# A change to a kernel

A Trainium2 kernel in raw Bass. Each change is traced through the code before it is run; then its result is given, and at the end why.

## The inputs

The reference program's inputs, by name, type and shape:

~~~text
x: float32 [2, 512, 128]
ctx_768: float32 [2, 154, 96]
g_xattn: float32 [1]
g_ffn: float32 [1]
L0_xattn_Wq: float32 [128, 128]
L0_xattn_bq: float32 [128]
L0_xattn_Wk: float32 [96, 128]
L0_xattn_bk: float32 [128]
L0_xattn_Wv: float32 [96, 128]
L0_xattn_bv: float32 [128]
L0_xattn_Wo: float32 [128, 128]
L0_xattn_bo: float32 [128]
L0_ffn_gate_w: float32 [128, 8]
L0_ffn_w1: float32 [8, 128, 512]
L0_ffn_b1: float32 [8, 512]
L0_ffn_w2: float32 [8, 512, 128]
L0_ffn_b2: float32 [8, 128]
~~~

## The kernel

This version passes the check below. Parts that the changes do not touch are left out, as marked.

~~~python
from contextlib import ExitStack
import concourse.bass as bass
from concourse import mybir
F32 = mybir.dt.float32
BF16 = mybir.dt.bfloat16
I32 = mybir.dt.int32
ALU = mybir.AluOpType
ACT = mybir.ActivationFunctionType
AX = mybir.AxisListType
P = 128
NB, NQ, C = 2, 512, 128
NK, CK = 154, 96
H, D = 16, 8
T = NB * NQ // P
TB = NQ // P
KL = NK - P
G, J = 4, 4
PR = H // 2
M = G // 2
RB = 3
E, FF = 8, 512
FC = FF // P
NBLK = T + E - 1
CE = C + E
ROW = 2 * C + E
NPT = 6
STK = 96
NC = 6
DV = D + 1
CK1 = CK + 1
U, UT = 4, 2
UQ = UT * P
WARM = (13, 14)
AHEAD = 8
CH = (J + 1) * G
SCALE = float(D) ** -0.5
CLAMP = 1e4
LIMIT = 0.95 * CLAMP / SCALE
GD, GA, GP = 14, 4, 4
EPS = 1e-5
# ... lines 41 to 47 left out
    def put(when, *step):
        at.setdefault(when, []).append(step)
# ... lines 50 to 82 left out
PLAN = {
# ... lines 84 to 88 left out
WIDE = ("ctxT", "xT", "v", "fold0", "fold1", "kT", "qT", "shift")
RING = ("k", "k2", "q", "kLT", "max", "turn", "back", "check", "out")
class Wide:
    def __init__(self, place, before):
        self.place, self.before, self.turn = place, before, None
def fillings(steps):
    last, count, open_, of = [0, 0], 0, None, {}
    held = [0, 0]
    def new():
        place = min((n for n in range(2) if open_ is None or n != open_[0].place), key=lambda n: held[n])
        return Wide(place, last[place])
# ... lines 100 to 119 left out
def program(nc, a, out):
    ctx = ExitStack()
    with ctx:
        def sb(name, shape, dt=F32):
            return ctx.enter_context(nc.sbuf_tensor(name, shape, dt))
        def sem(name):
            return ctx.enter_context(nc.semaphore(name))
# ... lines 127 to 136 left out
        b1r = sb("b1_rows", [E * FC, P]); b2 = sb("b2", [P, E, C])
        zf = sb("zeros_f", [P, P]); zb = sb("zeros_b", [P, P], BF16)
        idf = sb("ident_f", [P, P]); idb = sb("ident_b", [P, P], BF16)
# ... lines 140 to 143 left out
        one8 = sb("ones8", [P, E]); earlier = sb("earlier", [P, E])
        hi128 = sb("multiples_of_128", [P, NBLK + 1])
        tri = sb("before", [P, P], BF16); ones = sb("ones", [P, P], BF16)
# ... lines 147 to 168 left out
        rows = nc.dram_tensor("rows", (T * P, ROW), F32, kind="Internal").ap()
# ... lines 170 to 174 left out
        nbk = sb("blocks_gt", [P, E, T]); nb = sb("blocks", [P, E])
        base = sb("first_block", [P, E]); end = sb("block_end", [P, E])
        sl = sb("slot_of_expert", [P, T, E]); slot = sb("slot", [P, T])
        ge = sb("block_ge", [P, T, NBLK + 1]); hs = sb("block_number", [P, T]); lo = sb("slot_in_block", [P, T])
        olo = sb("slot_one_hot", [P, T, P], BF16); rhs = sb("block_one_hot", [P, T, 3, NBLK], BF16)
        tokf = sb("slot_token", [P, NBLK]); gi = sb("gather_index", [P, NBLK], I32)
        sif = sb("scatter_f", [P, NBLK]); si = sb("scatter_index", [P, NBLK], I32)
        bge = sb("block_past", [P, NBLK, E]); bef = sb("block_expert_f", [P, NBLK])
        be = sb("block_expert", [P, NBLK], I32); ub = sb("blocks_used", [P, 1], I32)
        b1 = sb("b1_T", [P, E * FC]); xgT = sb("gathered_T", [P, 2, P])
# ... lines 185 to 189 left out
        flat = pt[:].rearrange("p n c q -> p n (c q)")
# ... lines 191 to 197 left out
        ring = [ctx.enter_context(nc.psum_tensor(f"ring{i}", [P, 512], F32)) for i in range(RB)]
        pa = [ctx.enter_context(nc.psum_tensor(f"wide{i}", [P, 1024], F32)) for i in range(2)]
        pv = ctx.enter_context(nc.psum_tensor("pv", [P, 512], F32))
# ... lines 201 to 218 left out
        ring_full = sem("ring_full"); ring_free = sem("ring_free")
# ... lines 220 to 224 left out
        oh_ready = sem("oh_ready"); rank_ps = sem("rank_ps"); olo_ready = sem("olo_ready"); inv_ps = sem("inv_ps")
        index_ready = sem("index_ready"); expert_ready = sem("expert_ready")
# ... lines 227 to 229 left out
        b1_ps = sem("b1_ps"); b1_ready = sem("b1_ready"); gathered = [sem(f"gathered{i}") for i in range(NBLK)]
# ... lines 231 to 245 left out
        odd_known = freed[at_ring[("check", U - 1, 0)]]
        def wide_of(u, g):
            return turn_of[(2 * (J + 1) * (M * u + g) + 2 * J + 1) // 4]
        def blocks_used(eng):
            eng.wait_ge(expert_ready, 2)
            return eng.value_load(ub[0:1, 0:1], min_val=T, max_val=NBLK)
        def for_block(eng, used, i, work):
            if i < T:
                work(i)
            elif i < NBLK:
                with eng.If(used > i):
                    work(i)
        block = ctx.enter_context(nc.Block())
        def main_slots(b, at, n, step):
            o = ks[:, b * PR:(b + 1) * PR].rearrange("p r a m -> p (r a m)").rearrange("p (r m) -> p r m", m=2 * P)
            return [o[:, :, (P + D) * par + 16 * at:(P + D) * par + 16 * at + 16 * step * (n - 1) + 16].rearrange(
                "p r (c m) -> p r c m", m=16)[:, :, ::step, 0:D] for par in range(2)]
        def left_slots(at, n, step):
            return ksL[:, :, 16 * at:16 * at + 16 * step * (n - 1) + 16].rearrange("p g (c m) -> p g c m", m=16)[:, :, ::step, :]
# ... lines 265 to 291 left out
            def rows_of(n):
                for u in range(U):
                    sp.wait_ge(weight_ready, U * n + u + 1)
                    sp.dma_start(rv[:, UT * u:UT * u + UT, :], row[:, UT * u:UT * u + UT, :]).then_inc(rows_out, 16)
# ... lines 296 to 301 left out
        def _(act):
# ... lines 303 to 309 left out
            def exponentials(s):
                u = s[1]
                act.wait_ge(ld_ready, U * s[2] + u + 1)
                act.wait_ge(rstd2_ready, U * s[2] + u + 1)
                for t in range(UT * u, UT * u + UT):
                    last = nc.scalar.activation(le[:, t, :], ld[:, t, :], ACT.Exp, scale=rstd2[:, t:t + 1])
                last.then_inc(le_ready, 1)
            for s in steps:
# ... lines 318 to 410 left out
                elif kind == "pv":
                    act.wait_ge(pv_full, pvs + 1)
                    if pvs >= 2:
                        act.wait_ge(ring_full, at_ring[("turn", (pvs - 2) // M, (pvs - 2) % M)] + 1)
                    nc.scalar.activation(oT[:, pvs % 2, :], pv[:, 0:UQ], ACT.Copy).then_inc(oT_ready, 1)
                    pvs += 1
                if s == ("q", 1, 0):
                    act.wait_ge(gates_in, 32)
                    nc.scalar.activation(tg[:], gates[:], ACT.Tanh).then_inc(gates_ready, 1)
            act.wait_ge(ring_free, odd_known)
            with act.If(act.value_load(odd[0:1, 0:1], min_val=0, max_val=P * P) > 0):
                for b in range(NB):
                    with act.Fori(0, H) as h:
                        act.wait_ge(gp_pe, h * GP + (b * H * GP + 1))
                        nc.scalar.activation(gqk, pa[1][0:D, 0:NQ + NK], ACT.Copy).then_inc(gp_act, 1)
                        act.wait_ge(gp_dve, h * GD + (b * H * GD + 10))
                        nc.scalar.activation(gs, gs, ACT.Exp).then_inc(gp_act, 1)
                        act.wait_ge(gp_pe, h * GP + (b * H * GP + 3))
                        nc.scalar.activation(gpT[:, 0:NQ], pa[1][:, 0:NQ], ACT.Copy).then_inc(gp_act, 1)
                        nc.scalar.activation(gpT[0:KL, NQ:], pa[1][0:KL, NQ:], ACT.Copy).then_inc(gp_act, 1)
                for s in again:
                    if s[0] == "norm":
                        exponentials(s)
            act.wait_ge(act_warm, 1)
            nc.scalar.activation(warm[:, 1:2], warm[:, 0:1], ACT.Gelu).then_inc(act_warm, 1)
            def copy_turned(i):
                act.wait_ge(xgT_ps, i + 1)
                if i >= 2:
                    act.wait_ge(h_ps, i - 1)
                nc.scalar.activation(xgT[:, i % 2], turned[i % 2][:, 0:P], ACT.Copy).then_inc(xgT_ready, 1)
            def gelu(i):
                act.wait_ge(hb_ready, i + 1)
                if i >= 2:
                    act.wait_ge(y_ps, i - 1)
                nc.scalar.activation(hT[:, i % 2], hb[:, i % 2], ACT.Gelu).then_inc(hidden_ready, 1)
            used = blocks_used(act)
            copy_turned(0)
            copy_turned(1)
            for i in range(NBLK):
# ... lines 450 to 452 left out
        def _(pool):
# ... lines 454 to 470 left out
            def inverse_std(b):
                ts = slice(b * TB, (b + 1) * TB)
                pool.wait_ge(aggr, TB * (b + 1))
                nc.gpsimd.tensor_scalar(ve[:, ts], mv[:, ts, 1], EPS, None, ALU.add).then_inc(pl, 1)
                pool.wait_ge(pl, b + 1)
                pool.wait_ge(cleared_half, 1)
                nc.gpsimd.tensor_tensor(rstd[:, ts], ve[:, ts], mhalf[:, ts], ALU.pow).then_inc(rstd_ready, 1)
                pool.wait_ge(rstd_ready, b + 1)
                nc.gpsimd.tensor_tensor(std[:, ts], ve[:, ts], rstd[:, ts], ALU.mult).then_inc(std_ready, 1)
            inverse_std(0)
            nc.gpsimd.memset(qs[:, 0:UT, :, NC:, :], 0.0).then_inc(cleared_qs, 1)
# ... lines 482 to 491 left out
            for part in range(2):
                for j in range(J):
                    at = STK + H * part + j
                    o = ksL[:].rearrange("p (b g) m -> p b (g m)", b=NB)[:, :, at:at + (P + J) * (G - 1) + 1:P + J]
                    nc.gpsimd.tensor_copy(o, lmask[:, j:j + 1].unsqueeze(1).to_broadcast([P, NB, G])).then_inc(ones_ready, 1)
            pool.wait_ge(k0_ready, 4)
            pool.wait_ge(cleared_ks, 1)
# ... lines 499 to 503 left out
            for par in range(2):
                pool.wait_ge(k1_step, 2)
                nc.gpsimd.tensor_tensor(rest[:, :, par, :], src[:, :, par, :], main_slots(1, 2, 1, 1)[par][:, :, 0, :],
                                        ALU.subtract).then_inc(k1_rest, 1)
            for par in range(2):
                pool.wait_ge(k1_rest, 2)
                nc.gpsimd.tensor_copy(main_slots(1, 1, 2, 4)[par], rest[:, :, par:par + 1, :].to_broadcast([P, PR, 2, D])
                                      ).then_inc(k1_step, 1)
            for par in range(2):
                pool.wait_ge(k1_step, 4)
                nc.gpsimd.tensor_tensor(main_slots(1, 0, 1, 1)[par][:, :, 0, :], rest[:, :, par, :],
                                        main_slots(1, 1, 1, 1)[par][:, :, 0, :], ALU.subtract).then_inc(ks_ready[1], 1)
            nc.gpsimd.memset(v[:].rearrange("p b h m -> p (b h m)"), 0.0).then_inc(cleared_v, 1)
            nc.gpsimd.memset(vL[:].rearrange("p b h m -> p (b h m)"), 0.0).then_inc(cleared_v, 1)
# ... lines 518 to 533 left out
            pool.wait_ge(gw_mean, 1)
            nc.gpsimd.tensor_tensor(wq[:, C:], gw[:], gwm[:], ALU.subtract).then_inc(gwc_ready, 1)
            pool.wait_ge(gates_ready, 1)
            pool.wait_ge(bo_in, 16)
            pool.wait_ge(wide_full, fills[("fold0", 0, 0)][0].turn)
            nc.gpsimd.tensor_scalar(bias[:, 3, :], bias[:, 3, :], tg[:, 0:1], None, ALU.mult).then_inc(xb_ready, 1)
            pool.wait_ge(xb_ready, 1)
            for b in range(NB):
                pool.wait_ge(x_in[b], 16)
                nc.gpsimd.tensor_tensor(xb[:, b * TB:(b + 1) * TB, 0:C], x[:, b * TB:(b + 1) * TB, :],
                                        bias[:, 3:4, :].to_broadcast([P, TB, C]), ALU.add).then_inc(xb_ready, 1)
            nc.gpsimd.iota(iota_i[:], [[1, P]], base=0, channel_multiplier=0).then_inc(iotas, 1)
            nc.gpsimd.iota(ip_i[:], [[0, 1]], base=0, channel_multiplier=1).then_inc(iotas, 1)
            nc.gpsimd.memset(ones[:], 1.0).then_inc(iotas, 1)
            nc.gpsimd.memset(one8[:], 1.0).then_inc(iotas, 1)
            pool.wait_ge(iotas, 4)
            nc.gpsimd.tensor_copy(io[:], iota_i[:]).then_inc(consts2, 1)
            nc.gpsimd.tensor_copy(iob[:], iota_i[:]).then_inc(consts2, 1)
            nc.gpsimd.memset(base[:, 0:1], 0.0).then_inc(consts2, 1)
            nc.gpsimd.tensor_copy(ip[:], ip_i[:]).then_inc(consts2, 1)
            nc.gpsimd.affine_select(out=tri[:], in_=ones[:], compare_op=ALU.is_gt, fill=0.0, base=0,
                                    pattern=[[1, P]], channel_multiplier=-1).then_inc(consts2, 1)
            pool.wait_ge(consts2, 5)
            nc.gpsimd.tensor_scalar(earlier[:], io[:, 0:E], -0.5 / E, 0.5, ALU.mult, ALU.add).then_inc(consts2, 1)
            nc.gpsimd.tensor_scalar(hi128[:], io[:, 0:NBLK + 1], float(P), None, ALU.mult).then_inc(consts2, 1)
            def inverse_std2(u, n):
                ts = slice(UT * u, UT * u + UT)
                pool.wait_ge(aggr2, UT * (U * n + u + 1))
                nc.gpsimd.tensor_scalar(ve2[:, ts], mv2[:, ts, 1], EPS, None, ALU.add).then_inc(pl, 1)
                pool.wait_ge(pl, NB + U * n + u + 1)
                nc.gpsimd.tensor_tensor(rstd2[:, ts], ve2[:, ts], mhalf[:, ts], ALU.pow).then_inc(rstd2_ready, 1)
            pool.wait_ge(wide_free, fills[("fold1", 0, 0)][0].turn)
            pool.wait_ge(gates_ready, 1)
            nc.gpsimd.tensor_scalar(bog[:], bog[:], tg[:, 0:1], None, ALU.mult).then_inc(bog_ready, 1)
            pool.wait_ge(std_ready, 1)
            nc.gpsimd.tensor_tensor(xl[:, 0:TB, :], xl[:, 0:TB, :], std[:, 0:TB].unsqueeze(2).to_broadcast([P, TB, E]),
                                    ALU.mult).then_inc(xl_scaled, 1)
            pool.wait_ge(xl_scaled, 1)
            pool.wait_ge(bog_ready, 1)
            for u in range(U):
                ts = slice(UT * u, UT * u + UT)
                if u >= TB // UT:
                    pool.wait_ge(xl_ready, u - TB // UT + 1)
                nc.gpsimd.tensor_tensor(xb[:, ts, C:], xl[:, ts, :], bog[:].unsqueeze(1).to_broadcast([P, UT, E]),
                                        ALU.add).then_inc(xbl_ready, 1)
            for u in range(U):
                inverse_std2(u, 0)
            pool.wait_ge(ring_free, odd_known)
            with pool.If(pool.value_load(odd[0:1, 0:1], min_val=0, max_val=P * P) > 0):
                for u in range(U):
                    inverse_std2(u, 1)
                pool.wait_ge(oh_ready, 2 * U)
                pool.wait_ge(rows_out, 2 * 16 * U)
            ov = out.rearrange("b q c -> (b q) c")
            pool.wait_ge(rows_out, 16 * U)
            pool.wait_ge(index_ready, 1)
            def gather(i):
                nc.gpsimd.indirect_dma_start(xg[:, i, :], None, rows[:],
                                             bass.IndirectOffsetOnAxis(ap=gi[:, i:i + 1], axis=0)).then_inc(gathered[i], 16)
            def scatter(i):
                pool.wait_ge(yo_ready, i + 1)
                nc.gpsimd.indirect_dma_start(ov, bass.IndirectOffsetOnAxis(ap=si[:, i:i + 1], axis=0),
                                             yo[:, i % 4, :], None, bounds_check=T * P - 1,
                                             oob_is_err=False).then_inc(scattered[i % 4], 16)
            for i in range(AHEAD):
                gather(i)
            used = blocks_used(pool)
            pool.wait_ge(index_ready, 2)
            for i in range(NBLK):
                for_block(pool, used, i, scatter)
# ... lines 604 to 607 left out
        def _(dve):
            chain = {"sem": dv, "count": 0}
            def link(ins):
                chain["count"] += 1
                ins.then_inc(chain["sem"], 1)
                dve.wait_ge(chain["sem"], chain["count"])
            def statistics(b):
                dve.wait_ge(x_in[b], 16)
                for t in range(b * TB, (b + 1) * TB):
                    last = nc.vector.bn_stats(st[:, t, :], x[:, t, :])
                link(last)
                for t in range(b * TB, (b + 1) * TB):
                    nc.vector.bn_aggr(mv[:, t, :], st[:, t, :]).then_inc(aggr, 1)
            def normalise(b):
                dve.wait_ge(rstd_ready, b + 1)
                for t in range(b * TB, (b + 1) * TB):
                    nc.vector.tensor_scalar(xn[:, t, :], x[:, t, :], mv[:, t, 0:1], rstd[:, t:t + 1],
                                            ALU.subtract, ALU.mult).then_inc(xn_ready, 1)
            nc.vector.memset(ks[:].rearrange("p n a m -> p (n a m)").bitcast(F32), 0.0).then_inc(cleared_ks, 1)
            dve.wait_ge(cleared_ks, 1)
# ... lines 628 to 637 left out
            def step(s):
# ... lines 639 to 647 left out
                if kind == "k":
# ... lines 649 to 651 left out
                    for par in range(2):
                        last = nc.vector.tensor_tensor(rest[:, :, par, :], src[:, :, par, :],
                                                       main_slots(0, 2, 1, 1)[par][:, :, 0, :], ALU.subtract)
                    last.then_inc(ring_free, 1)
                    dve.wait_ge(ring_free, freed[r])
                    for par in range(2):
                        last = nc.vector.tensor_copy(main_slots(0, 1, 2, 4)[par],
                                                     rest[:, :, par:par + 1, :].to_broadcast([P, PR, 2, D]))
                    link(last)
                    for par in range(2):
                        nc.vector.tensor_tensor(main_slots(0, 0, 1, 1)[par][:, :, 0, :], rest[:, :, par, :],
                                                main_slots(0, 1, 1, 1)[par][:, :, 0, :], ALU.subtract).then_inc(ks_ready[0], 1)
                elif kind == "k2":
                    dve.wait_ge(k0_ready, 4)
# ... lines 666 to 718 left out
                elif kind == "max":
                    t, part = UT * u + n // 5, n % 5
                    dve.wait_ge(ring_full, r + 1)
                    if part < 4:
                        nc.vector.tensor_reduce(mm[:, t, 4 * part:4 * part + 4],
                                                bank[:].rearrange("p (h k) -> p h k", k=P), AX.X,
                                                ALU.max).then_inc(ring_free, 1)
                    else:
                        nc.vector.tensor_reduce(ml[:, t, :], bank[:].rearrange("p (h k) -> p h k", k=32)[:, :, 0:KL],
                                                AX.X, ALU.max).then_inc(ring_free, 1)
                    if n == 5 * UT - 1:
                        ts = slice(UT * u, UT * u + UT)
                        dve.wait_ge(ring_free, freed[r])
                        dve.wait_ge(cleared_ms, 1)
                        link(nc.vector.tensor_tensor(mx[:, ts, :], mm[:, ts, :], ml[:, ts, :], ALU.max))
                        link(nc.vector.tensor_scalar(ms[:, ts, STK:STK + H], mx[:, ts, :], -1.0, None, ALU.mult))
                        nc.vector.scalar_tensor_tensor(ms[:, ts, STK + H:P], mx[:, ts, :], -1.0,
                                                       ms[:, ts, STK:STK + H], ALU.mult, ALU.subtract).then_inc(shift_ready, 1)
                        if u == U - 1:
                            mxf = mx[:].rearrange("p t h -> p (t h)")
# ... lines 739 to 742 left out
                elif kind == "turn":
# ... lines 744 to 748 left out
                    nc.vector.tensor_tensor(
                        ot[:, u % 2, :, 64 * n:64 * n + 64].rearrange("p t (h d) -> p t h d", d=D),
                        got.rearrange("p (t h) m -> p t h m", t=UT)[:, :, :, 0:D],
                        rc.rearrange("p (t h) -> p t h", t=UT).unsqueeze(3).to_broadcast([P, UT, 2 * J, D]),
                        ALU.mult).then_inc(ring_free, 1)
                elif kind == "tally":
                    link(nc.vector.scalar_tensor_tensor(fine[:], rcs[:], 2.0, fine[:], ALU.is_le, ALU.mult))
                    with nc.allow_low_precision("whole numbers up to 128"):
                        nc.vector.tensor_reduce(finec[:], fine[:], AX.X, ALU.add).then_inc(tally_ready, 1)
                elif kind == "check":
                    dve.wait_ge(ring_full, r + 1)
                    nc.vector.tensor_scalar(odd[:], bank[:, 0:1], -1.0, float(P * P), ALU.mult, ALU.add).then_inc(ring_free, 1)
                elif kind == "back":
                    dve.wait_ge(ring_full, r + 1)
                    nc.vector.tensor_copy(onT[:, u % 2], bank[:, 0:UQ]).then_inc(ring_free, 1)
                elif kind == "out":
                    dve.wait_ge(ring_full, r + 1)
                    dve.wait_ge(xb_ready, 3)
                    dve.wait_ge(xbl_ready, u + 1)
                    dve.wait_ge(consts2, 7)
                    ts = slice(UT * u, UT * u + UT)
                    nc.vector.scalar_tensor_tensor(row[:, ts, C:], bank[:, 0:UT * CE].rearrange("p (t c) -> p t c", c=CE),
                                                   tg[:, 0:1], xb[:, ts, :], ALU.mult, ALU.add).then_inc(x2_ready, 1)
                    dve.wait_ge(x2_ready, U * n + u + 1)
                    link(nc.vector.tensor_reduce(lmax[:, ts], logits[:, ts, :], AX.X, ALU.max))
                    for t in range(UT * u, UT * u + UT):
# ... lines 775 to 778 left out
                    nc.vector.tensor_tensor(oh[:, ts, :], eq[:, ts, :], em[:, ts].unsqueeze(2).to_broadcast([P, UT, E]),
                                            ALU.is_equal).then_inc(oh_ready, 1)
                    nc.vector.tensor_tensor(ld[:, ts, :], logits[:, ts, :], lmax[:, ts].unsqueeze(2).to_broadcast([P, UT, E]),
                                            ALU.subtract).then_inc(ld_ready, 1)
                    for t in range(UT * u, UT * u + UT):
                        last = nc.vector.bn_stats(st2[:, t, :], x2[:, t, :])
                    link(last)
                    for t in range(UT * u, UT * u + UT):
                        nc.vector.bn_aggr(mv2[:, t, :], st2[:, t, :]).then_inc(aggr2, 1)
                elif kind == "norm":
                    dve.wait_ge(rstd2_ready, U * n + u + 1)
                    for t in range(UT * u, UT * u + UT):
                        nc.vector.tensor_scalar(xn2[:, t, :], x2[:, t, :], mv2[:, t, 0:1], rstd2[:, t:t + 1],
                                                ALU.subtract, ALU.mult).then_inc(xn2_ready, 1)
                    ts = slice(UT * u, UT * u + UT)
                    dve.wait_ge(xn2_ready, UT * (U * n + u + 1))
                    dve.wait_ge(le_ready, U * n + u + 1)
                    link(nc.vector.tensor_reduce(ls[:, ts], le[:, ts, :], AX.X, ALU.add))
                    link(nc.vector.reciprocal(lr[:, ts], ls[:, ts]))
                    nc.vector.tensor_scalar(row[:, ts, 2 * C], lr[:, ts], tg[:, 1:2], None, ALU.mult).then_inc(weight_ready, 1)
            for s in steps:
                step(s)
            dve.wait_ge(bk_in, 16)
            dve.wait_ge(ring_free, odd_known)
            is_odd = dve.value_load(odd[0:1, 0:1], min_val=0, max_val=P * P)
            with dve.If(is_odd > 0):
                chain["sem"], chain["count"], before = gp_link, 0, chain["count"]
                dve.wait_ge(bk_in, 16)
                link(nc.vector.memset(gone, 1.0))
                nc.vector.memset(gmean, 1.0 / NK).then_inc(gp_mean, 1)
                dve.wait_ge(gp_left, 1)
                nc.vector.tensor_copy(vf[0:KL, 1].rearrange("p b c -> p (b c)"), ring[1][0:KL, 0:NB * C]).then_inc(gp_left_ready, 1)
                nc.vector.tensor_copy(vf[:, 0].rearrange("p b c -> p (b c)"), ring[1][:, NB * C:2 * NB * C]).then_inc(gp_left_ready, 1)
                for b in range(NB):
                    with dve.Fori(0, H) as h:
                        done = [0]
                        def then(ins):
                            done[0] += 1
                            ins.then_inc(gp_dve, 1)
                            dve.wait_ge(gp_dve, h * GD + (b * H * GD + done[0]))
# ... lines 819 to 836 left out
                        then(nc.vector.tensor_copy(xn[:, b * TB:(b + 1) * TB, cols],
                                                   pv[:, 0:TB * D].rearrange("p (t d) -> p t d", d=D)))
                        assert done[0] == GD
                link(nc.vector.tensor_reduce(gnc[:], gn[:], AX.X, ALU.add))
                dve.wait_ge(gp_mean, 2)
                link(nc.vector.tensor_scalar(others[:], pv[:, 0:1], -1.0, float(P * NB * H * TB * NK), ALU.mult, ALU.add))
                with dve.If(dve.value_load(others[0:1, 0:1], min_val=0, max_val=P * NB * H * TB * NK) > 0):
                    for t in range(T):
                        nc.vector.tensor_copy(xn[:, t, :], ring[0][:, (t // TB) * C:(t // TB) * C + C]).then_inc(gp_out, 1)
                    dve.wait_ge(gp_out, T)
                nc.vector.tensor_copy(gm[:, 0:1], gnc[:]).then_inc(gp_link, 1)
                chain["count"] += 1
                dve.wait_ge(rows_out, 16 * U)
                for s in again:
                    step(s)
                chain["sem"], chain["count"] = dv, before
            dve.wait_ge(rank_ps, 1)
            cnt = pv[:, T * E:T * E + E]
            dve.wait_ge(oh_ready, U)
            link(nc.vector.tensor_tensor(nbk[:], cnt.unsqueeze(2).to_broadcast([P, E, T]),
                                         hi128[:, 0:T].unsqueeze(1).to_broadcast([P, E, T]), ALU.is_gt))
            link(nc.vector.tensor_reduce(nb[:], nbk[:], AX.X, ALU.add))
            link(nc.vector.tensor_tensor_scan(base[:, 1:E], one8[:, 1:E], nb[:, 0:E - 1], 0.0, ALU.mult, ALU.add))
            link(nc.vector.scalar_tensor_tensor(sl[:], base[:].unsqueeze(1).to_broadcast([P, T, E]), float(P),
                                                pv[:, 0:T * E].rearrange("p (t e) -> p t e", e=E), ALU.mult, ALU.add))
            link(nc.vector.tensor_tensor(sl[:], sl[:], oh[:], ALU.mult))
            link(nc.vector.tensor_reduce(slot[:], sl[:], AX.X, ALU.add))
            link(nc.vector.tensor_tensor(ge[:], slot[:].unsqueeze(2).to_broadcast([P, T, NBLK + 1]),
                                    hi128[:].unsqueeze(1).to_broadcast([P, T, NBLK + 1]), ALU.is_ge))
            link(nc.vector.tensor_reduce(hs[:], ge[:, :, 1:], AX.X, ALU.add))
            link(nc.vector.scalar_tensor_tensor(lo[:], hs[:], -float(P), slot[:], ALU.mult, ALU.add))
            for t in range(T):
                nc.vector.tensor_scalar(olo[:, t, :], iob[:], lo[:, t:t + 1], None, ALU.is_equal).then_inc(olo_ready, 1)
            link(nc.vector.tensor_tensor(rhs[:, :, 0, :], ge[:, :, 0:NBLK], ge[:, :, 1:NBLK + 1], ALU.subtract))
            nc.vector.tensor_scalar(rhs[:, :, 1, :], rhs[:, :, 0, :], ip[:], None, ALU.mult).then_inc(olo_ready, 1)
            nc.vector.tensor_tensor(rhs[:, :, 2, :], rhs[:, :, 0, :], hi128[:, 0:T].unsqueeze(2).to_broadcast([P, T, NBLK]),
                                    ALU.mult).then_inc(olo_ready, 1)
            link(nc.vector.tensor_tensor(end[:], base[:], nb[:], ALU.add))
            link(nc.vector.tensor_tensor(bge[:], io[:, 0:NBLK].unsqueeze(2).to_broadcast([P, NBLK, E]),
                                         end[:].unsqueeze(1).to_broadcast([P, NBLK, E]), ALU.is_ge))
            link(nc.vector.tensor_reduce(bef[:], bge[:], AX.X, ALU.add))
            nc.vector.tensor_scalar(be[:], bef[:], float(E - 1), None, ALU.min).then_inc(expert_ready, 1)
            nc.vector.tensor_copy(ub[:], end[:, E - 1:E]).then_inc(expert_ready, 1)
            dve.wait_ge(inv_ps, 1)
            inv = ring[1][:, 0:3 * NBLK].rearrange("p (a i) -> p a i", a=3)
            link(nc.vector.tensor_reduce(tokf[:], inv[:, 1:3].rearrange("p a i -> p i a"), AX.X, ALU.add))
            nc.vector.tensor_copy(gi[:], tokf[:]).then_inc(index_ready, 1)
            link(nc.vector.scalar_tensor_tensor(sif[:], inv[:, 0], -float(2 * T * P), tokf[:], ALU.mult, ALU.add))
            nc.vector.tensor_scalar(si[:], sif[:], float(2 * T * P), None, ALU.add).then_inc(index_ready, 1)
            dve.wait_ge(b1_ps, 1)
            nc.vector.tensor_copy(b1[:], ring[0][:, 0:E * FC]).then_inc(b1_ready, 1)
            dve.wait_ge(b1_ready, 1)
            dve.wait_ge(w1_in, 32)
            dve.wait_ge(b2_in, 16)
            dve.wait_ge(expert_ready, 2)
            ex = {}
            def load_expert(i):
                if i < NBLK:
                    ex[i] = nc.vector.value_load(be[0:1, i:i + 1], min_val=0, max_val=E - 1)
            def weights(i):
                if i >= 2:
                    dve.wait_ge(h_ps, i - 1)
                src = w1[:].rearrange("d e f -> d (e f)")[:, bass.ds(ex[i] * FF, FF)]
                nc.vector.tensor_copy(w1c[:, i % 2, :], src).then_inc(w1c_ready, 1)
            def finish(i):
                dve.wait_ge(y_ps, i + 1)
                bsl = b2[:].rearrange("p e c -> p (e c)")[:, bass.ds(ex[i] * C, C)]
                nc.vector.tensor_tensor(yb[:, i % 2, :], ring[i % 2][:, 0:C], bsl, ALU.add).then_inc(y_read, 1)
                dve.wait_ge(y_read, i + 1)
                if i >= 4:
                    dve.wait_ge(scattered[i % 4], 16 * (i // 4))
                g = xg[:, i, :]
                nc.vector.scalar_tensor_tensor(yo[:, i % 4, :], yb[:, i % 2, :], g[:, 2 * C:2 * C + 1], g[:, C:2 * C],
                                               ALU.mult, ALU.add).then_inc(yo_ready, 1)
            def biased(i):
                dve.wait_ge(h_ps, i + 1)
                if i >= 2:
                    dve.wait_ge(hidden_ready, i - 1)
                bb = b1[:, bass.ds(ex[i] * FC, FC)].unsqueeze(2).to_broadcast([P, FC, P])
                nc.vector.tensor_tensor(hb[:, i % 2].rearrange("p (c q) -> p c q", c=FC),
                                        pa[i % 2][:, 0:FF].rearrange("p (c q) -> p c q", c=FC), bb, ALU.add).then_inc(hb_ready, 1)
            used = blocks_used(dve)
            load_expert(0)
# ... lines 920 to 929 left out
        def _(pe):
            def stay_warm(where, n):
                for _ in range(n):
                    nc.tensor.matmul(where[:, 0:512], zb[:], zb[:].unsqueeze(1).to_broadcast([P, 4, P]), start=True, stop=True)
            pvs = [0]
            def step(s):
# ... lines 936 to 938 left out
                if s in at_ring:
                    r = at_ring[s]
                    bank = ring[r % RB]
                    if r >= RB:
                        before = ringed[r - RB]
                        if before[0] == "out":
                            pe.wait_ge(x2_ready, U * before[2] + before[1] + 1)
                        else:
                            pe.wait_ge(ring_free, freed[r - RB])
                if kind == "warm":
                    if u == 0:
                        pe.wait_ge(zeros, 2)
                    if u == 2:
                        pe.wait_ge(oT_ready, U * M)
                    stay_warm(pv, n)
                if kind in WIDE:
# ... lines 955 to 958 left out
                if kind == "ctxT":
# ... lines 960 to 963 left out
                    nc.tensor.transpose(wide[0:CK, 256:256 + NB * KL], cx[0:NB * KL, 2, :],
                                        idf[0:NB * KL, 0:NB * KL]).then_inc(wide_full, 1)
                elif kind == "xT":
                    pe.wait_ge(xn_ready, TB * (u + 1))
# ... lines 968 to 1096 left out
                elif kind == "pv":
                    pe.wait_ge(wide_free, wide_of(u, n))
                    pe.wait_ge(wide_free, fills[("v", 0, 0)][0].turn)
                    if pvs[0]:
                        pe.wait_ge(oT_ready, pvs[0])
                    c0 = 10 * (M * u + n)
                    pieces = [pt[:, ((c0 + c) // 4) % NPT, (c0 + c) % 4, :] for c in range(10)]
# ... lines 1104 to 1113 left out
                elif kind == "turn":
                    pe.wait_ge(oT_ready, M * u + n + 1)
                    for t in range(UT):
                        last = nc.tensor.transpose(bank[:, t * P:(t + 1) * P], oT[:, (M * u + n) % 2, t * P:(t + 1) * P], idf[:])
                    last.then_inc(ring_full, 1)
                elif kind == "back":
                    if n == 0:
                        pe.wait_ge(ring_free, freed[at_ring[("turn", u, M - 1)]])
                    for t in range(UT):
                        src = xn[:, UT * u + t, :] if n else ot[:, u % 2, t, :]
                        last = nc.tensor.transpose(bank[:, t * P:(t + 1) * P], src, idf[:])
                    last.then_inc(ring_full, 1)
                elif kind == "check":
                    pe.wait_ge(tally_ready, 1)
                    nc.tensor.matmul(bank[:, 0:1], ones[:], finec[:], start=True, stop=True).then_inc(ring_full, 1)
                elif kind == "out":
                    pe.wait_ge(ring_free, freed[at_ring[("back", u, n)]])
                    pe.wait_ge(wo_in, 16)
                    pe.wait_ge(folded, 2)
                    for t in range(UT):
                        last = nc.tensor.matmul(bank[:, t * CE:(t + 1) * CE], onT[:, u % 2, t * P:(t + 1) * P], wo[:],
                                                start=True, stop=True)
                    last.then_inc(ring_full, 1)
            for s in steps:
                step(s)
            pe.wait_ge(ring_free, odd_known)
            is_odd = pe.value_load(odd[0:1, 0:1], min_val=0, max_val=P * P)
            with pe.If(is_odd > 0):
                pe.wait_ge(oT_ready, U * M)
                pe.wait_ge(x2_ready, U)
                pe.wait_ge(gp_mean, 1)
                for b in range(NB):
                    nc.tensor.matmul(ring[1][0:KL, b * C:(b + 1) * C], cxL[:, b, 0, 0:KL], wv[:], start=True, stop=True)
                    last = nc.tensor.matmul(ring[1][:, (NB + b) * C:(NB + b + 1) * C], cxT[:, b * P:(b + 1) * P], wv[:],
                                            start=True, stop=True)
                last.then_inc(gp_left, 1)
                pe.wait_ge(gp_left_ready, 2)
                for b in range(NB):
                    with pe.Fori(0, H) as h:
                        pe.wait_ge(gp_dve, h * GD + (b * H * GD + 4))
                        for n, at, src in ((0, 0, xnT[:, b * NQ:(b + 1) * NQ]), (1, NQ, cxT[0:CK, b * P:(b + 1) * P]),
# ... lines 1155 to 1175 left out
                                             vmain[:, bass.ds(h * D + b * C, D)], start=True, stop=False)
                            last = nc.tensor.matmul(pv[:, t * D:(t + 1) * D], gpT[0:KL, NQ + t * P:NQ + (t + 1) * P],
                                                    vleft[0:KL, bass.ds(h * D + b * C, D)], start=False, stop=True)
                        last.then_inc(gp_pe, 1)
                pe.wait_ge(gp_dve, NB * H * GD)
                pe.wait_ge(gp_link, 2)
                nc.tensor.matmul(pv[:, 0:1], gone[:, 0:P], gnc[:], start=True, stop=True)
                for b in range(NB):
                    nc.tensor.matmul(ring[0][:, b * C:(b + 1) * C], gmean, vf[:, 0, b, :], start=True, stop=False)
                    last = nc.tensor.matmul(ring[0][:, b * C:(b + 1) * C], gmean[0:KL, :], vf[0:KL, 1, b, :],
                                            start=False, stop=True)
                last.then_inc(gp_mean, 1)
                pe.wait_ge(gp_link, 4)
                for s in again:
                    step(s)
                pe.wait_ge(oh_ready, 2 * U)
            pe.wait_ge(oT_ready, U * M)
            pe.wait_ge(consts2, 7)
            pe.wait_ge(oh_ready, U)
            flat = oh[:].rearrange("p t e -> p (t e)")
            nc.tensor.matmul(pv[:, 0:T * E], tri[:], flat, start=True, stop=False, skip_group_check=True)
            for d in range(1, T):
                nc.tensor.matmul(pv[:, d * E:T * E], ones[:], flat[:, 0:(T - d) * E], start=False, stop=True,
                                 skip_group_check=True)
            for t in range(T):
                last = nc.tensor.matmul(pv[:, T * E:T * E + E], ones[:], flat[:, t * E:(t + 1) * E], start=False, stop=True,
                                        skip_group_check=True)
            last.then_inc(rank_ps, 1)
            pe.wait_ge(b1_in, 16)
            pe.wait_ge(x2_ready, U)
            nc.tensor.transpose(ring[0][:, 0:E * FC], b1r[:], idf[0:E * FC, 0:E * FC]).then_inc(b1_ps, 1)
            stay_warm(pa[0], WARM[0])
            pe.wait_ge(olo_ready, T + 2)
            for t in range(T):
                last = nc.tensor.matmul(ring[1][:, 0:3 * NBLK], olo[:, t, :], rhs[:, t].rearrange("p a i -> p (a i)"),
                                        start=(t == 0), stop=(t == T - 1))
            last.then_inc(inv_ps, 1)
            stay_warm(pa[0], WARM[1])
            pe.wait_ge(index_ready, 1)
            pe.wait_ge(b1_ready, 1)
            pe.wait_ge(w2_in, 16 * E)
            pe.wait_ge(expert_ready, 2)
            def turn_rows(i):
                pe.wait_ge(gathered[i], 16)
                if i >= 2:
                    pe.wait_ge(xgT_ready, i - 1)
                nc.tensor.transpose(turned[i % 2][:, 0:P], xg[:, i, 0:C], idf[:]).then_inc(xgT_ps, 1)
            def first_half(i):
                pe.wait_ge(xgT_ready, i + 1)
                pe.wait_ge(w1c_ready, i + 1)
                if i >= 2:
                    pe.wait_ge(hb_ready, i - 1)
                for c in range(FC):
                    last = nc.tensor.matmul(pa[i % 2][:, c * P:(c + 1) * P], w1c[:, i % 2, c * P:(c + 1) * P], xgT[:, i % 2],
                                            start=True, stop=True)
                last.then_inc(h_ps, 1)
            def second_half(i):
                e = nc.tensor.value_load(be[0:1, i:i + 1], min_val=0, max_val=E - 1)
                pe.wait_ge(hidden_ready, i + 1)
                if i >= 2:
                    pe.wait_ge(y_read, i - 1)
                for c in range(FC):
                    last = nc.tensor.matmul(ring[i % 2][:, 0:C], hT[:, i % 2, c * P:(c + 1) * P],
                                            w2f[:, bass.ds(e * (FC * C) + c * C, C)], start=(c == 0), stop=(c == FC - 1))
                last.then_inc(y_ps, 1)
# ... lines 1241 to 1251 left out
NAMES = ["x", "ctx_768", "g_xattn", "g_ffn", "L0_xattn_Wq", "L0_xattn_bq", "L0_xattn_Wk", "L0_xattn_bk",
         "L0_xattn_Wv", "L0_xattn_bv", "L0_xattn_Wo", "L0_xattn_bo", "L0_ffn_gate_w", "L0_ffn_w1",
         "L0_ffn_b1", "L0_ffn_w2", "L0_ffn_b2"]
def kernel(**inputs):
# ... lines 1256 to 1260 left out
    for name in NAMES:
        arr = np.ascontiguousarray(inputs[name])
        arrays[f"in_{name}"] = arr
        a[name] = nc.dram_tensor(f"in_{name}", arr.shape, mybir.dt.from_np(arr.dtype), kind="ExternalInput").ap()
    out = nc.dram_tensor("out_x", (NB, NQ, C), F32, kind="ExternalOutput").ap()
# ... lines 1266 to 1269 left out
~~~

## The check

Each version is built for the chip and then run in the instruction-level simulator with its race detector on. The run must end, and the outputs must be finite and agree with the reference within bounds. A version can fail by a data race, a semaphore race, a deadlock, NaN or inf, wrong values, a read of memory that it has not written, or a refusal by the build. The simulator fills memory that was never written with NaN and refuses most reads of bytes that still belong to an earlier tile. The race detector takes semaphore waits and drains, with what follows from them, as order. Queue order serves between TensorE's matmuls and transposes, except in the row-tile case below; on another engine it does not order a compute instruction's write after an earlier compute instruction's read, whatever the distance. It also counts as data races, when nothing orders them, two engines on one PSUM bank and 32-partition quadrant, reads included; two matmuls from different row tiles of one tiling mode into one bank and quadrant; and two Pool instructions in which different Q7 cores both read or both write the same 16 partitions, the cores being counted from each operand's start partition. A wait on an engine's compute instruction covers its earlier compute instructions. Most reads of SBUF or PSUM bytes last written under another tensor's name are refused, padding included.

## Change 1, to the kernel above

~~~diff
--- before.py
+++ after.py
@@ -431,6 +431,7 @@
                 for s in again:
                     if s[0] == "norm":
                         exponentials(s)
+                act.wait_ge(expert_ready, 4)
             act.wait_ge(act_warm, 1)
             nc.scalar.activation(warm[:, 1:2], warm[:, 0:1], ACT.Gelu).then_inc(act_warm, 1)
             def copy_turned(i):
@@ -582,8 +583,9 @@
             with pool.If(pool.value_load(odd[0:1, 0:1], min_val=0, max_val=P * P) > 0):
                 for u in range(U):
                     inverse_std2(u, 1)
-                pool.wait_ge(oh_ready, 2 * U)
                 pool.wait_ge(rows_out, 2 * 16 * U)
+                pool.wait_ge(index_ready, 4)
+                pool.wait_ge(expert_ready, 4)
             ov = out.rearrange("b q c -> (b q) c")
             pool.wait_ge(rows_out, 16 * U)
             pool.wait_ge(index_ready, 1)
@@ -799,6 +801,44 @@
             for s in steps:
                 step(s)
             dve.wait_ge(bk_in, 16)
+            def dispatch(n):
+                dve.wait_ge(rank_ps, n + 1)
+                cnt = pv[:, T * E:T * E + E]
+                dve.wait_ge(oh_ready, U * (n + 1))
+                link(nc.vector.tensor_tensor(nbk[:], cnt.unsqueeze(2).to_broadcast([P, E, T]),
+                                             hi128[:, 0:T].unsqueeze(1).to_broadcast([P, E, T]), ALU.is_gt))
+                link(nc.vector.tensor_reduce(nb[:], nbk[:], AX.X, ALU.add))
+                link(nc.vector.tensor_tensor_scan(base[:, 1:E], one8[:, 1:E], nb[:, 0:E - 1], 0.0, ALU.mult, ALU.add))
+                link(nc.vector.scalar_tensor_tensor(sl[:], base[:].unsqueeze(1).to_broadcast([P, T, E]), float(P),
+                                                    pv[:, 0:T * E].rearrange("p (t e) -> p t e", e=E), ALU.mult, ALU.add))
+                link(nc.vector.tensor_tensor(sl[:], sl[:], oh[:], ALU.mult))
+                link(nc.vector.tensor_reduce(slot[:], sl[:], AX.X, ALU.add))
+                link(nc.vector.tensor_tensor(ge[:], slot[:].unsqueeze(2).to_broadcast([P, T, NBLK + 1]),
+                                        hi128[:].unsqueeze(1).to_broadcast([P, T, NBLK + 1]), ALU.is_ge))
+                link(nc.vector.tensor_reduce(hs[:], ge[:, :, 1:], AX.X, ALU.add))
+                link(nc.vector.scalar_tensor_tensor(lo[:], hs[:], -float(P), slot[:], ALU.mult, ALU.add))
+                for t in range(T):
+                    nc.vector.tensor_scalar(olo[:, t, :], iob[:], lo[:, t:t + 1], None, ALU.is_equal).then_inc(olo_ready, 1)
+                link(nc.vector.tensor_tensor(rhs[:, :, 0, :], ge[:, :, 0:NBLK], ge[:, :, 1:NBLK + 1], ALU.subtract))
+                nc.vector.tensor_scalar(rhs[:, :, 1, :], rhs[:, :, 0, :], ip[:], None, ALU.mult).then_inc(olo_ready, 1)
+                nc.vector.tensor_tensor(rhs[:, :, 2, :], rhs[:, :, 0, :], hi128[:, 0:T].unsqueeze(2).to_broadcast([P, T, NBLK]),
+                                        ALU.mult).then_inc(olo_ready, 1)
+                link(nc.vector.tensor_tensor(end[:], base[:], nb[:], ALU.add))
+                link(nc.vector.tensor_tensor(bge[:], io[:, 0:NBLK].unsqueeze(2).to_broadcast([P, NBLK, E]),
+                                             end[:].unsqueeze(1).to_broadcast([P, NBLK, E]), ALU.is_ge))
+                link(nc.vector.tensor_reduce(bef[:], bge[:], AX.X, ALU.add))
+                nc.vector.tensor_scalar(be[:], bef[:], float(E - 1), None, ALU.min).then_inc(expert_ready, 1)
+                nc.vector.tensor_copy(ub[:], end[:, E - 1:E]).then_inc(expert_ready, 1)
+                dve.wait_ge(inv_ps, n + 1)
+                inv = ring[1][:, 0:3 * NBLK].rearrange("p (a i) -> p a i", a=3)
+                link(nc.vector.tensor_reduce(tokf[:], inv[:, 1:3].rearrange("p a i -> p i a"), AX.X, ALU.add))
+                nc.vector.tensor_copy(gi[:], tokf[:]).then_inc(index_ready, 1)
+                link(nc.vector.scalar_tensor_tensor(sif[:], inv[:, 0], -float(2 * T * P), tokf[:], ALU.mult, ALU.add))
+                nc.vector.tensor_scalar(si[:], sif[:], float(2 * T * P), None, ALU.add).then_inc(index_ready, 1)
+            dispatch(0)
+            dve.wait_ge(b1_ps, 1)
+            nc.vector.tensor_copy(b1[:], ring[0][:, 0:E * FC]).then_inc(b1_ready, 1)
+            dve.wait_ge(b1_ready, 1)
             dve.wait_ge(ring_free, odd_known)
             is_odd = dve.value_load(odd[0:1, 0:1], min_val=0, max_val=P * P)
             with dve.If(is_odd > 0):
@@ -849,43 +889,8 @@
                 dve.wait_ge(rows_out, 16 * U)
                 for s in again:
                     step(s)
+                dispatch(1)
                 chain["sem"], chain["count"] = dv, before
-            dve.wait_ge(rank_ps, 1)
-            cnt = pv[:, T * E:T * E + E]
-            dve.wait_ge(oh_ready, U)
-            link(nc.vector.tensor_tensor(nbk[:], cnt.unsqueeze(2).to_broadcast([P, E, T]),
-                                         hi128[:, 0:T].unsqueeze(1).to_broadcast([P, E, T]), ALU.is_gt))
-            link(nc.vector.tensor_reduce(nb[:], nbk[:], AX.X, ALU.add))
-            link(nc.vector.tensor_tensor_scan(base[:, 1:E], one8[:, 1:E], nb[:, 0:E - 1], 0.0, ALU.mult, ALU.add))
-            link(nc.vector.scalar_tensor_tensor(sl[:], base[:].unsqueeze(1).to_broadcast([P, T, E]), float(P),
-                                                pv[:, 0:T * E].rearrange("p (t e) -> p t e", e=E), ALU.mult, ALU.add))
-            link(nc.vector.tensor_tensor(sl[:], sl[:], oh[:], ALU.mult))
-            link(nc.vector.tensor_reduce(slot[:], sl[:], AX.X, ALU.add))
-            link(nc.vector.tensor_tensor(ge[:], slot[:].unsqueeze(2).to_broadcast([P, T, NBLK + 1]),
-                                    hi128[:].unsqueeze(1).to_broadcast([P, T, NBLK + 1]), ALU.is_ge))
-            link(nc.vector.tensor_reduce(hs[:], ge[:, :, 1:], AX.X, ALU.add))
-            link(nc.vector.scalar_tensor_tensor(lo[:], hs[:], -float(P), slot[:], ALU.mult, ALU.add))
-            for t in range(T):
-                nc.vector.tensor_scalar(olo[:, t, :], iob[:], lo[:, t:t + 1], None, ALU.is_equal).then_inc(olo_ready, 1)
-            link(nc.vector.tensor_tensor(rhs[:, :, 0, :], ge[:, :, 0:NBLK], ge[:, :, 1:NBLK + 1], ALU.subtract))
-            nc.vector.tensor_scalar(rhs[:, :, 1, :], rhs[:, :, 0, :], ip[:], None, ALU.mult).then_inc(olo_ready, 1)
-            nc.vector.tensor_tensor(rhs[:, :, 2, :], rhs[:, :, 0, :], hi128[:, 0:T].unsqueeze(2).to_broadcast([P, T, NBLK]),
-                                    ALU.mult).then_inc(olo_ready, 1)
-            link(nc.vector.tensor_tensor(end[:], base[:], nb[:], ALU.add))
-            link(nc.vector.tensor_tensor(bge[:], io[:, 0:NBLK].unsqueeze(2).to_broadcast([P, NBLK, E]),
-                                         end[:].unsqueeze(1).to_broadcast([P, NBLK, E]), ALU.is_ge))
-            link(nc.vector.tensor_reduce(bef[:], bge[:], AX.X, ALU.add))
-            nc.vector.tensor_scalar(be[:], bef[:], float(E - 1), None, ALU.min).then_inc(expert_ready, 1)
-            nc.vector.tensor_copy(ub[:], end[:, E - 1:E]).then_inc(expert_ready, 1)
-            dve.wait_ge(inv_ps, 1)
-            inv = ring[1][:, 0:3 * NBLK].rearrange("p (a i) -> p a i", a=3)
-            link(nc.vector.tensor_reduce(tokf[:], inv[:, 1:3].rearrange("p a i -> p i a"), AX.X, ALU.add))
-            nc.vector.tensor_copy(gi[:], tokf[:]).then_inc(index_ready, 1)
-            link(nc.vector.scalar_tensor_tensor(sif[:], inv[:, 0], -float(2 * T * P), tokf[:], ALU.mult, ALU.add))
-            nc.vector.tensor_scalar(si[:], sif[:], float(2 * T * P), None, ALU.add).then_inc(index_ready, 1)
-            dve.wait_ge(b1_ps, 1)
-            nc.vector.tensor_copy(b1[:], ring[0][:, 0:E * FC]).then_inc(b1_ready, 1)
-            dve.wait_ge(b1_ready, 1)
             dve.wait_ge(w1_in, 32)
             dve.wait_ge(b2_in, 16)
             dve.wait_ge(expert_ready, 2)
@@ -1136,6 +1141,33 @@
                     last.then_inc(ring_full, 1)
             for s in steps:
                 step(s)
+            def rank(n):
+                pe.wait_ge(oT_ready, U * M)
+                pe.wait_ge(consts2, 7)
+                pe.wait_ge(oh_ready, U * (n + 1))
+                flat = oh[:].rearrange("p t e -> p (t e)")
+                nc.tensor.matmul(pv[:, 0:T * E], tri[:], flat, start=True, stop=False, skip_group_check=True)
+                for d in range(1, T):
+                    nc.tensor.matmul(pv[:, d * E:T * E], ones[:], flat[:, 0:(T - d) * E], start=False, stop=True,
+                                     skip_group_check=True)
+                for t in range(T):
+                    last = nc.tensor.matmul(pv[:, T * E:T * E + E], ones[:], flat[:, t * E:(t + 1) * E], start=False, stop=True,
+                                            skip_group_check=True)
+                last.then_inc(rank_ps, 1)
+            def inverse(n):
+                pe.wait_ge(olo_ready, (T + 2) * (n + 1))
+                for t in range(T):
+                    last = nc.tensor.matmul(ring[1][:, 0:3 * NBLK], olo[:, t, :], rhs[:, t].rearrange("p a i -> p (a i)"),
+                                            start=(t == 0), stop=(t == T - 1))
+                last.then_inc(inv_ps, 1)
+            rank(0)
+            pe.wait_ge(ring_free, odd_known)
+            pe.wait_ge(b1_in, 16)
+            pe.wait_ge(x2_ready, U)
+            nc.tensor.transpose(ring[0][:, 0:E * FC], b1r[:], idf[0:E * FC, 0:E * FC]).then_inc(b1_ps, 1)
+            stay_warm(pa[0], WARM[0])
+            inverse(0)
+            stay_warm(pa[0], WARM[1])
             pe.wait_ge(ring_free, odd_known)
             is_odd = pe.value_load(odd[0:1, 0:1], min_val=0, max_val=P * P)
             with pe.If(is_odd > 0):
@@ -1188,29 +1220,10 @@
                 pe.wait_ge(gp_link, 4)
                 for s in again:
                     step(s)
-                pe.wait_ge(oh_ready, 2 * U)
-            pe.wait_ge(oT_ready, U * M)
-            pe.wait_ge(consts2, 7)
-            pe.wait_ge(oh_ready, U)
-            flat = oh[:].rearrange("p t e -> p (t e)")
-            nc.tensor.matmul(pv[:, 0:T * E], tri[:], flat, start=True, stop=False, skip_group_check=True)
-            for d in range(1, T):
-                nc.tensor.matmul(pv[:, d * E:T * E], ones[:], flat[:, 0:(T - d) * E], start=False, stop=True,
-                                 skip_group_check=True)
-            for t in range(T):
-                last = nc.tensor.matmul(pv[:, T * E:T * E + E], ones[:], flat[:, t * E:(t + 1) * E], start=False, stop=True,
-                                        skip_group_check=True)
-            last.then_inc(rank_ps, 1)
-            pe.wait_ge(b1_in, 16)
-            pe.wait_ge(x2_ready, U)
-            nc.tensor.transpose(ring[0][:, 0:E * FC], b1r[:], idf[0:E * FC, 0:E * FC]).then_inc(b1_ps, 1)
-            stay_warm(pa[0], WARM[0])
-            pe.wait_ge(olo_ready, T + 2)
-            for t in range(T):
-                last = nc.tensor.matmul(ring[1][:, 0:3 * NBLK], olo[:, t, :], rhs[:, t].rearrange("p a i -> p (a i)"),
-                                        start=(t == 0), stop=(t == T - 1))
-            last.then_inc(inv_ps, 1)
-            stay_warm(pa[0], WARM[1])
+                rank(1)
+                inverse(1)
+                pe.wait_ge(index_ready, 4)
+                pe.wait_ge(expert_ready, 4)
             pe.wait_ge(index_ready, 1)
             pe.wait_ge(b1_ready, 1)
             pe.wait_ge(w2_in, 16 * E)
~~~

### Trace

1. Hunks in order.
 - ACT: `act.wait_ge(expert_ready, 4)` is added at the end of the odd branch.
 - Pool: in its odd branch `oh_ready, 2 * U` goes; `index_ready, 4` and `expert_ready, 4` come.
 - DVE: the expert dispatch becomes `dispatch(n)`. `dispatch(0)` and the b1 copy move ahead of the odd test. Touched: pv, ring[1], ring[0], `dv` links, `olo_ready`, `expert_ready`, `index_ready`, `b1_ready`.
 - DVE: `dispatch(1)` closes the odd branch; the old copy after it goes.
 - PE: `rank(n)` and `inverse(n)` are defined. `rank(0)`, the b1 transpose, both warm-ups and `inverse(0)` run ahead of the odd test.
 - PE: `rank(1)`, `inverse(1)` and two waits for 4 end the odd branch; the old code after it goes.

2. Semaphore totals. T = 8, E = 8, NBLK = 15, U = 4. One dispatch raises `olo_ready` by T + 2 = 10, `expert_ready` by 2, `index_ready` by 2; PE raises `rank_ps` and `inv_ps` by 1 each. With the branch untaken the totals are 10, 2, 2, 1, 1; taken, 20, 4, 4, 2, 2. The waits `(T + 2) * (n + 1)`, `rank_ps, n + 1`, `inv_ps, n + 1`, `U * (n + 1)` = 4 then 8, and the 4s, match. Each semaphore has one incrementing engine in the printed code and only rises, so no wait has two possible sources.

3. Does the untaken path deadlock? PE after its steps waits `oT_ready` 8 (U*M with M = 2), `consts2` 7, `oh_ready` 4, all from the steps and from Pool's code before its branch. DVE waits `rank_ps` 1, then raises `olo_ready` to 10 before it waits `inv_ps` 1. PE meanwhile does the b1 transpose, warms, waits 10 and raises `inv_ps`. DVE then takes `b1_ps` 1, already signalled. No loop.

4. Does the taken path deadlock? DVE enters after `dispatch(0)`. PE enters after `inverse(0)` and waits `gp_mean` 1, raised by DVE inside. DVE's `again` needs Pool's `inverse_std2(u, 1)` and ACT's exponentials; both stand before the new waits for 4. SP's second rows need `weight_ready`, raised in `again`, before `dispatch(1)`. `rank(1)` needs `oh_ready` 8, from `again`; `inverse(1)` needs 20. Then 4 and 4 arrive and ACT, Pool and PE leave. The b1 load itself is issued in left-out lines; the printed `pe.wait_ge(b1_in, 16)` does not show where, so nothing is drawn from that.

5. `rank(0)` now writes pv before `pe.wait_ge(ring_free, odd_known)`. Could pv still be read? Its readers in the steps are ACT's copies, each raising `oT_ready`; `pe.wait_ge(oT_ready, U * M)` inside `rank` covers all 8. Other pv writers in the steps, the warm-ups among them, are PE's, in PE order. `finec` and `odd` lie elsewhere, and the odd wait comes directly after.

6. ring[0] and ring[1] before the branch. The transpose waits odd_known and `x2_ready` 4, so the last "out" reads are done. `inverse(0)` waits `olo_ready` 10, raised by DVE after all its steps. pa[0] is written by warm-ups with the same preceding waits as the untaken path had before.

7. Inside the branch PE writes ring[1] with the `wv` matmuls. Can DVE still be reading `inv` there? DVE raises `gp_mean` after `dispatch(0)`, the b1 copy and a link; PE's `pe.wait_ge(gp_mean, 1)` covers every earlier DVE read, ring[0] and pv included. So the first dispatch is out of those banks by then.

8. After the fallback, `rank(1)` writes pv. The last pv reader is `others`, third on `gp_link`; PE waited `gp_link, 4`. `inverse(1)` writes ring[1] after `olo_ready` 20, which DVE reaches past `again`'s reads. The ring turns of `again` keep their own waits; their indices come from the left-out plan.

9. `chain` bookkeeping. `dispatch(0)` links on `dv`, and `before` is taken inside the branch, after it, so it holds the raised count. In the branch gone = 1, gnc = 2, others = 3, gm = 4; PE's waits for 2 and 4 stay true. `dispatch(1)` links on `gp_link` before `chain["sem"], chain["count"] = dv, before`, so its counts continue from `again`. An inverted order would have broken this; the added line stands above the reset.

10. Overwrites by the second round. `oh` is rewritten by `again` after DVE waited `rank_ps` 1. `olo` and `rhs` are rewritten after `inv_ps` 1. `nbk`, `sl`, `ge`, `tokf`, `sif` were read by DVE instructions followed by a completed link or by the wait on `b1_ready`, which covers all earlier DVE work, the `si` write among it. DVE queue order alone is not relied on.

11. `be`, `ub`, `gi`, `si` rewritten while others read? ACT reads `ub` through `blocks_used`, which waits only 2. In the taken branch ACT has passed 4 first. Pool's gathers read `gi` after `index_ready` 4, and its `ub` read follows `expert_ready` 4. PE's `be` reads follow 4 as well. On DVE, `dve.wait_ge(expert_ready, 2)` is already met by the first round; but in `dispatch(1)` the links on `tokf` and `sif` follow the `be` and `ub` writes, and waiting on them covers those. The loaded values are the second round's.

12. Removed waits. Pool lost `oh_ready, 2 * U`; `expert_ready` 4 comes later on the same DVE chain and implies it. PE's `oh_ready, 2 * U` now sits in `rank(1)`. `rows_out, 2 * 16 * U` stays, so gathers see the second rows.

13. First blocks. `first_half(0)` and `(1)` write pa[0] and pa[1] without their own reader wait. In the taken path PE waited `expert_ready` 4, past all DVE reads; ACT's pa[1] copies precede PE's later work through `gp_act`/`gp_pe`, partly in left-out lines and unchanged. `second_half(0)` and `(1)` write ring[0] and ring[1]: PE waits `b1_ready` 1 for the first, and `y_ps` work needs Pool's gathers, hence `index_ready`. The `inv` read for `sif` is the last on ring[1]; DVE raises `w1c_ready` only after it and `first_half` waits for that.

14. b1 is produced once, before the branch, in its own tensor, under its own name. The fallback prints no write to it; `vf` and views such as `gone` are defined in left-out lines. Names moved into functions (`flat`, `cnt`, `inv`, `last`) are local there and have no printed use afterwards. No operand is new in kind.

15. Nothing found fails in the printed lines. The riskiest new access is a read of `be`/`ub` across the second round, closed by the waits for 4 on ACT, Pool and PE and by `link` on DVE; next is ring[1] reuse in the fallback, closed by `gp_mean`. The forecast is a pass, with residual doubt in the left-out views and the place of the b1 load.

Verdict before the run: it passes the check (chance of passing: 86 in 100).

### Result

The version passed the check.

## Why change 1 passed

A near version failed with a data race:

~~~text
PsumBankConflict: PSUM bank conflict (core 0): DVE READ(ring0) and the earlier PE WRITE(ring0) both use PSUM bank 0, partitions 0-31, and nothing orders them: the earlier instruction is PE instruction #553 and engine DVE is only synchronized with PE instructions through #534.
Prior Instruction I-3197 :  PE Matmult wait:S[x2_ready]>=4 out=[dt.float32@ring0_set:[[512, 128], [1, 32]]] in=[dt.float32@ident_f_set:[[128, 32], [1, 32]], dt.float32@b1_rows_set:[[128, 32], [1, 128]]] start_tensor_calc=True stop_tensor_calc=True is_transpose=True tile_size=(32, 128) tile_position=(0, 0)  update:S[b1_ps]++1
[cut]
~~~

From that version to this one:

~~~diff
--- before.py
+++ after.py
@@ -1162,4 +1162,5 @@
                 last.then_inc(inv_ps, 1)
             rank(0)
+            pe.wait_ge(ring_free, odd_known)
             pe.wait_ge(b1_in, 16)
             pe.wait_ge(x2_ready, U)
~~~

The easiest place to break was the b1 transpose into `ring[0]`, now run before the odd test. In the earlier kernel it stood after `pe.wait_ge(ring_free, odd_known)`, which preceded the odd branch on PE. The version that passed keeps that wait directly after `rank(0)`, ahead of the transpose.

The near version differs by only that line. There the transpose waited on `S[x2_ready]>=4`, which covers the "out" reads. The message says PE wrote `ring0` as instruction #553 while DVE, about to read `ring0`, was synchronized only through #534. The DVE read is not named. It is likely the "check" step's `tensor_scalar` on `bank[:, 0:1]`: its increment of `ring_free` is what `odd_known = freed[at_ring[("check", U - 1, 0)]]` stands for. The b1 copy is excluded, since it waits `b1_ps` first. Which ring bank "check" uses comes from left-out lines.

The deciding rule, given in the task's checker text and applied in the message, is that two engines on one PSUM bank and quadrant need an order, reads included. The Trainium skill's PSUM page states the same hazard for the chip. `ring_free` at `odd_known` supplies the order.

The trace in hindsight. The forecast was right. Step 6 decided it: "The transpose waits odd_known and `x2_ready` 4". It named the protecting line but tied it to the last "out" reads; it did not name the "check" read, which `x2_ready` does not cover and which is the likely partner in the near version's message.

One remark does not hold on the printed lines: step 9's "An inverted order would have broken this". With the reset first, `dispatch(1)` would link on `dv` from `before`, its increments and waits would still match inside the branch, and no printed `link` follows the branch. The verdict did not rest on it. Recounted: 10, 2, 2, 1, 1 for one round and 20, 4, 4, 2, 2 for two; `U * M` is 8; `gp_link` reaches 3 at `others` and 4 at the `gm` copy.

Steps 4, 8 and 13 rested partly on left-out lines. The pass settles the doubt on the b1 load for the path that ran; whether the odd branch was taken is not shown.

To carry over. When PE code that writes a reused PSUM bank moves ahead of a branch, name the other engine's last reader of that bank, and check that the wait which stood before the branch moves with it or that another wait covers that reader. A wait on an engine's compute instruction, such as the one that raises `x2_ready`, covers that engine's earlier compute instructions, reads among them; it does not cover a small read that the engine makes afterwards, as the "check" step's likely is.
